# A change to a kernel

A Trainium2 kernel in raw Bass. Each change is traced through the code before it is run; then its result is given, and at the end why.

## The inputs

From the reference program:

~~~python
kernel_name = 'mk_perceiver_d1_seqx_r2_a02c39'
~~~

The reference program's inputs, by name, type and shape:

~~~text
x: float32 [32, 32, 512]
ctx_1024: float32 [32, 257, 512]
mask_BxS2_bf1: bool [32, 257]
L0_xattn_Wq: float32 [512, 512]
L0_xattn_bq: float32 [512]
L0_xattn_Wkv: float32 [512, 1024]
L0_xattn_bkv: float32 [1024]
L0_xattn_Wo: float32 [512, 512]
L0_xattn_bo: float32 [512]
L0_attn_c_attn_kernel: float32 [1536, 512]
L0_attn_c_attn_bias: float32 [1536]
L0_attn_c_proj_kernel: float32 [512, 512]
L0_attn_c_proj_bias: float32 [512]
L0_ffn_gate_w: float32 [8, 512]
L0_ffn_gate_b: float32 [8]
L0_ffn_expert_w: float32 [8, 512, 512]
L0_ffn_expert_b: float32 [8, 512]
~~~

## The kernel

This version passes the check below. Parts that the changes do not touch are left out, as marked.

~~~python
from contextlib import ExitStack
import numpy as np
import concourse.bass as bass
from concourse import mybir
F32 = mybir.dt.float32
F32R = mybir.dt.float32r
U8 = mybir.dt.uint8
U32 = mybir.dt.uint32
I32 = mybir.dt.int32
ALU = mybir.AluOpType
ACT = mybir.ActivationFunctionType
AX = mybir.AxisListType
P = 128
B, S, D, LK = 32, 32, 512, 257
H, HD = 16, 32
KC = D // P
G = H // 4
TILES = B * S // P
BT = P // S
NE = 8
LKP = LK + 1
EPS = 1e-5
X_SCALE = 64.0 ** -0.5
BLOW = 8.0
A_SCALE = float(np.float32(1.0) / np.sqrt(np.float32(HD)))
WK, WQ, WV, WO, AQ, AK, AV, AP_, E0 = range(9)
SLOT = (0, 1, 2, 3, 1, 0, 2, 3)
R_BQ, R_BV, R_BO, R_AQ, R_AK, R_AV, R_AP = range(7)
C_ID = 0
C_COSK = C_ID + P
C_SINK = C_COSK + LKP
C_COSQ = C_SINK + LKP
C_SINQ = C_COSQ + HD // 2
C_HMX = C_SINQ + HD // 2
C_HMS = C_HMX + 4
C_CAUSAL = C_HMS + 4
C_EYE = C_CAUSAL + S
C_SAME = C_EYE + S
C_ALL = C_SAME + P
SLOTS = 2 * B * S // P + NE - 1
AHEAD = 4
LAST_ROUND = (SLOTS - AHEAD + 1) // AHEAD
POOL_EXPERTS = range(2, 7)
R_BEFORE = 0
R_ONES = R_BEFORE + P
R_IOTA = R_ONES + P
R_TILE = R_IOTA + P
R_UPTO = R_TILE + NE
R_TOKEN = R_UPTO + NE * NE
R_SPARE = R_TOKEN + TILES
R_ALL = R_SPARE + 1
# ... lines 52 to 64 left out
    def angles(n):
        pos = np.float32(10.0) * (np.arange(n, dtype=np.float32) / np.float32(n))
        return (pos[:, None] * inv).astype(np.float32).astype(np.float64)
# ... lines 68 to 82 left out
def perceiver(nc, x_in, ctx_in, ctx_last_in, mask_in, w_in, bias_in, bias_cols_in, gate_w_in, gate_b_in,
              expert_b_in, const_in, route_in, out):
    with ExitStack() as top:
        def sem(name):
            return top.enter_context(nc.semaphore(name))
        def sbuf(stack, name, shape, dt=F32):
            return stack.enter_context(nc.sbuf_tensor(name, shape, dt))
# ... lines 90 to 106 left out
        bank = [top.enter_context(nc.psum_tensor(f"bank{i}", [P, 512], F32)) for i in range(4)]
        quad = top.enter_context(nc.psum_tensor("quad", [P, 4, 512], F32))
# ... lines 109 to 126 left out
        def raw_count(n):
            return 16 * (n // 2 + n % 2)
        def ln_dve_stats(dve, n, xt):
            dve.bn_stats(stats[:], xt).then_inc(s_stats, 1)
            dve.wait_ge(s_stats, n + 1)
            dve.memset(tick[:, G:G + 1], 0.0)
            dve.bn_aggr(mv[:], stats[:]).then_inc(s_mv, 1)
            dve.wait_ge(s_mv, n + 1)
            dve.tensor_scalar(vareps[:], mv[:, 1:2], EPS, None, ALU.add).then_inc(s_var, 1)
        def ln_pool(pool, n):
            pool.wait_ge(s_var, n + 1)
            pool.tensor_tensor(rstd[:], vareps[:], neghalf[:], ALU.pow).then_inc(s_rstd, 1)
        with ExitStack() as ph:
            def sb(name, shape, dt=F32):
                return sbuf(ph, name, shape, dt)
# ... lines 142 to 198 left out
                def weight(n):
                    if n == WK + 2:
                        sp.wait_ge(s_wklo, KC)
                    elif n > WK + 2:
                        sp.wait_ge(s_wlo, n - 2)
                    sp.dma_start(wraw[n % 2][:], w_in[n]).then_inc(s_wraw[n % 2], 16)
                def ctx(b, j):
                    sp.dma_start(craw[j % 2][:], ctx_in[b]).then_inc(s_ctx[j % 2], 16)
# ... lines 207 to 222 left out
                def step(t, j, last):
                    b = t * BT + j
                    if not (last and j >= BT - 2):
                        sp.wait_ge(s_clo, b + 1)
                        ctx(b + 2, j)
                def body(t, last=False):
                    for j in range(BT):
                        step(t, j, last)
                body(0)
                weight(AQ)
                weight(AK)
                with sp.Fori(1, TILES - 1) as t:
                    body(t)
                body(TILES - 1, last=True)
                weight(AV)
                for i in range(2):
                    sp.wait_ge(s_clo, B - 1 + i)
                    rows = bias_in[R_AQ + 2 * i:R_AQ + 2 * i + 2, :].partition_broadcast(P)
                    sp.dma_start(craw[i][:].rearrange("p c n -> p (c n)")[:, 0:2 * D].rearrange("p (r n) -> p r n", r=2),
                                 rows).then_inc(s_bias2, 16)
                weight(AP_)
            @block.gpsimd
            def _(pool):
                pool.memset(neghalf[:], -0.5).then_inc(s_zero, 1)
                def k_sin(b):
                    pool.wait_ge(s_kev, (b + 1) * 4)
                    if not (isinstance(b, int) and b == 0):
                        pool.wait_ge(s_kr, b)
                    pool.tensor_tensor(ksin[:], kb[:], sink, ALU.mult).then_inc(s_ksin, 1)
                def p_last(b):
                    pool.wait_ge(s_norm, (b + 1) * G)
                    if not (isinstance(b, int) and b == 0):
                        pool.wait_ge(s_last, b)
                    pool.tensor_tensor(pdiag[:], pr[:, :, LK - 1].unsqueeze(2).to_broadcast([P, G, S]), eye,
                                       ALU.mult).then_inc(s_pdiag, 1)
                def q_blocks(b, t, j):
                    pool.wait_ge(s_qt, t + 1)
                    if not (isinstance(b, int) and b < 2):
                        pool.wait_ge(s_sc, (b - 1) * G)
                    q = qt[:, :, j * S:(j + 1) * S].unsqueeze(2).to_broadcast([P, G, 4, S])
                    pool.tensor_tensor(qbd[j % 2][:].rearrange("p g (h q) -> p g h q", h=4), q, hmx,
                                       ALU.mult).then_inc(s_qbd, 1)
                pool.wait_ge(s_const, 16)
                ln_pool(pool, 0)
                k_sin(0)
                q_blocks(0, 0, 0)
                def wo_lo():
                    pool.wait_ge(s_whi, WO)
                    pool.wait_ge(s_wlo, WO - 1)
                    pool.tensor_tensor(wlo[WO][:], wraw[WO % 2][:], whi[WO][:].bitcast(F32),
                                       ALU.subtract).then_inc(s_wlo, 1)
                def body(t, last=False):
                    for j in range(BT):
                        if not (last and j == BT - 1):
                            if j < BT - 1:
                                q_blocks(t * BT + j + 1, t, j + 1)
                            else:
                                q_blocks(t * BT + BT, t + 1, 0)
                            k_sin(t * BT + j + 1)
                        p_last(t * BT + j)
                        if j == 0:
                            ln_pool(pool, t + 1)
                        if j == 0 and isinstance(t, int) and t == 0:
                            wo_lo()
                body(0)
                with pool.Fori(1, TILES - 1) as t:
                    body(t)
                body(TILES - 1, last=True)
                ln_pool(pool, TILES + 1)
            @block.scalar
            def _(act):
                def w_hi(n):
                    act.wait_ge(s_wraw[n % 2], raw_count(n))
                    act.activation(whi[SLOT[n]][:], wraw[n % 2][:], ACT.Copy).then_inc(s_whi, 1)
                def ctx_hi_at(t, j2):
                    b = t * BT + j2
                    act.wait_ge(s_ctx[j2 % 2], (t * 2 + j2 // 2 + 1) * 16)
                    if not (isinstance(b, int) and b < 2):
                        act.wait_ge(s_proj, (b - 1) * 6)
                    act.activation(chi[j2 % 2][:], craw[j2 % 2][:], ACT.Copy).then_inc(s_chi, 1)
                def k_evac(b, m):
                    act.wait_ge(s_proj, b * 6 + m + 1)
                    if m == 0 and not (isinstance(b, int) and b == 0):
                        act.wait_ge(s_kcos, b)
                        act.wait_ge(s_ksin, b)
                    act.activation(kb[:, m, :], proj[m % 3][:, 0:LKP], ACT.Identity,
                                   bias=bias_cols[:, m:m + 1]).then_inc(s_kev, 1)
                def exp(b, g):
                    n = b * G + g
                    act.wait_ge(s_sm, n + 1)
                    if not (isinstance(b, int) and b == 0):
                        act.wait_ge(s_ptp, n - G + 1)
                        if g == 0:
                            act.wait_ge(s_pdiag, b)
                    act.activation(pr[:, g, 0:LK], sm[g % 2][:], ACT.Exp, bias=nmax[:, g:g + 1], scale=-1.0,
                                   accum_out=rsum[:, g:g + 1]).then_inc(s_exp, 1)
                def pt_evac(b, g):
                    n = b * G + g
                    act.wait_ge(s_ptp, n + 1)
                    if not (isinstance(b, int) and n < 2):
                        act.wait_ge(s_av, n - 1)
                    act.activation(pt[g % 2][:], ptp[:, 0:2 * P], ACT.Copy).then_inc(s_pt, 1)
                def o_hi(b, t, j):
                    act.wait_ge(s_osum, b + 1)
                    if j == 0 and not (isinstance(t, int) and t == 0):
                        act.wait_ge(s_wo, t)
                    act.activation(othi[:, :, j * S:(j + 1) * S], osum[:], ACT.Copy).then_inc(s_ohi, 1)
                def mask_bias(b, j):
                    if not (isinstance(b, int) and b < 2):
                        act.wait_ge(s_sm, (b - 1) * G)
                    act.activation(mb[j % 2][:], maskb8[:, b, :], ACT.Copy, bias=-3e38, scale=3e38).then_inc(s_mb, 1)
                def xt_hi(t):
                    act.wait_ge(s_xtp, t + 1)
                    if not (isinstance(t, int) and t == 0):
                        act.wait_ge(s_qmm, t)
                    act.activation(xthi[:], extra.rearrange("p (c n) -> p c n", c=KC), ACT.Copy).then_inc(s_xthi, 1)
                def qt_evac(t):
                    act.wait_ge(s_qtp, t + 1)
                    if not (isinstance(t, int) and t == 0):
                        act.wait_ge(s_qbd, t * BT)
                    act.activation(qt[:], extra.rearrange("p (g n) -> p g n", g=G), ACT.Copy).then_inc(s_qt, 1)
                ctx_hi_at(0, 0)
                for c in range(KC):
                    act.wait_ge(s_wk[c], 16)
                    act.activation(whi[WK][:, c, :], wraw[0][:, c, :], ACT.Copy).then_inc(s_wkhi, 1)
                act.wait_ge(s_biask, 16)
                k_evac(0, 0)
                w_hi(WQ)
                for m in range(1, 4):
                    k_evac(0, m)
                xt_hi(0)
                act.wait_ge(s_clast, 16)
                act.activation(chi[1][:, :, 0:B], craw[1][:, :, 0:B], ACT.Copy).then_inc(s_clhi, 1)
                w_hi(WV)
                act.wait_ge(s_vl, 1)
                ctx_hi_at(0, 1)
                w_hi(WO)
                qt_evac(0)
                act.wait_ge(s_maskin, 16)
                mask_bias(0, 0)
                def body(t, last=False):
                    for j in range(BT):
                        b = t * BT + j
                        more = not (last and j == BT - 1)
                        if more:
                            k_evac(b + 1, 0)
                        if j == 3 and not last:
                            qt_evac(t + 1)
                        if j == 1:
                            xt_hi(t + 1)
                        exp(b, 0)
                        if not (j == 0 and isinstance(t, int) and t == 0):
                            o_hi(b - 1, t if j > 0 else t - 1, (j + BT - 1) % BT)
                        if more:
                            k_evac(b + 1, 1)
                        exp(b, 1)
                        if last and j == 3:
                            act.wait_ge(s_proj, B * 6)
                            w_hi(AV)
                        if more:
                            k_evac(b + 1, 2)
                        pt_evac(b, 0)
                        exp(b, 2)
                        if more:
                            k_evac(b + 1, 3)
                            mask_bias(b + 1, j + 1)
                        pt_evac(b, 1)
                        exp(b, 3)
                        if last and j == 2:
                            act.wait_ge(s_proj, B * 6 - 2)
                            w_hi(AK)
                        if not (last and j >= BT - 2):
                            ctx_hi_at(t, j + 2)
                        pt_evac(b, 2)
                        pt_evac(b, 3)
                        if last and j == 0:
                            act.wait_ge(s_qmm, TILES)
                            w_hi(AQ)
                body(0)
                with act.Fori(1, TILES - 1) as t:
                    body(t)
                body(TILES - 1, last=True)
                o_hi(B - 1, TILES - 1, BT - 1)
            @block.vector
            def _(dve):
                def w_lo(n):
                    dve.wait_ge(s_whi, n)
                    dve.tensor_tensor(wlo[SLOT[n]][:], wraw[n % 2][:], whi[SLOT[n]][:].bitcast(F32),
                                      ALU.subtract).then_inc(s_wlo, 1)
                def ctx_lo(b, j):
                    dve.wait_ge(s_chi, b + 1)
                    dve.tensor_tensor(clo[j % 2][:], craw[j % 2][:], chi[j % 2][:].bitcast(F32),
                                      ALU.subtract).then_inc(s_clo, 1)
                def ln(t, xt):
                    ln_dve_stats(dve, t, xt)
                    dve.wait_ge(s_rstd, t + 1)
                    if not (isinstance(t, int) and t == 0):
                        dve.wait_ge(s_xtp, t)
                    dve.tensor_scalar(xn[:], xt, mv[:, 0:1], rstd[:, 0:1], ALU.subtract,
                                      ALU.mult).then_inc(s_xn, 1)
                def xt_lo(t):
                    dve.wait_ge(s_xthi, t + 1)
                    dve.tensor_tensor(xtlo[:], extra.rearrange("p (c n) -> p c n", c=KC), xthi[:].bitcast(F32),
                                      ALU.subtract).then_inc(s_xtlo, 1)
                def q_rope(t):
                    dve.wait_ge(s_qmm, t + 1)
                    if not (isinstance(t, int) and t == 0):
                        dve.wait_ge(s_qtp, t)
                    dve.tensor_tensor(qb[:], extra, bias[:, R_BQ, :], ALU.add).then_inc(s_qb, 1)
                    dve.wait_ge(s_qb, t + 1)
                    qv = qb[:].rearrange("p (a i) -> p a i", i=16)
                    dve.tensor_tensor(qcos[:].rearrange("p (a i) -> p a i", i=16), qv, cosq, ALU.mult)
                    dve.tensor_tensor(qsin[:].rearrange("p (a i) -> p a i", i=16), qv, sinq,
                                      ALU.mult).then_inc(s_qcos, 1)
                    dve.wait_ge(s_qcos, t + 1)
                    ev, od = slice(0, D // 2), slice(D // 2, D)
                    dve.tensor_tensor(qr[:, :, 0:64], qcos[:, ev].rearrange("p (g n) -> p g n", g=G),
                                      qsin[:, od].rearrange("p (g n) -> p g n", g=G), ALU.subtract)
                    dve.tensor_tensor(qr[:, :, 64:128], qsin[:, ev].rearrange("p (g n) -> p g n", g=G),
                                      qcos[:, od].rearrange("p (g n) -> p g n", g=G), ALU.add).then_inc(s_qr, 1)
                def k_cos(b):
                    dve.wait_ge(s_kev, (b + 1) * 4)
                    dve.tensor_tensor(kcos[:], kb[:], cosk, ALU.mult).then_inc(s_kcos, 1)
                def k_rotate(b, j):
                    dve.wait_ge(s_kcos, b + 1)
                    dve.wait_ge(s_ksin, b + 1)
                    if not (isinstance(b, int) and b < 2):
                        dve.wait_ge(s_sc, (b - 1) * G)
                    pairs = kr[j % 2][:].rearrange("p (a two) n -> p a two n", two=2)
                    for half in range(2):
                        rows = slice(half * 64, half * 64 + 64)
                        dve.tensor_tensor(pairs[0:64, :, half, :], kcos[rows, 0:2, :], ksin[rows, 2:4, :], ALU.subtract)
                        last = dve.tensor_tensor(pairs[64:128, :, half, :], ksin[rows, 0:2, :], kcos[rows, 2:4, :], ALU.add)
                    last.then_inc(s_kr, 1)
                def v_evac(b, j, c):
                    dve.wait_ge(s_proj, b * 6 + 4 + c + 1)
                    if c == 0 and not (isinstance(b, int) and b < 2):
                        dve.wait_ge(s_av, (b - 1) * G)
                    dve.tensor_tensor(v[j % 2][:, c, :], proj[(4 + c) % 3][:], bias[:, R_BV, :],
                                      ALU.add).then_inc(s_vev, 1)
                def masked(b, j, g):
                    n = b * G + g
                    dve.wait_ge(s_sc, n + 1)
                    if g == 0:
                        dve.wait_ge(s_mb, b + 1)
                    if not (isinstance(b, int) and n < 2):
                        dve.wait_ge(s_exp, n - 1)
                    dve.memset(tick[:, g:g + 1], 0.0)
                    dve.tensor_tensor_reduce(sm[g % 2][:], score[g % 2][:, 0:LK], mb[j % 2][:], -BLOW, 3.4e38,
                                             ALU.add, ALU.min, nmax[:, g:g + 1]).then_inc(s_sm, 1)
                def norm(b, g):
                    n = b * G + g
                    dve.wait_ge(s_exp, n + 1)
                    dve.reciprocal(rinv[:, g:g + 1], rsum[:, g:g + 1]).then_inc(s_rinv, 1)
                    dve.wait_ge(s_rinv, n + 1)
                    dve.tensor_scalar(pr[:, g, 0:LK], pr[:, g, 0:LK], rinv[:, g:g + 1], None,
                                      ALU.mult).then_inc(s_norm, 1)
                def o_sum(b):
                    dve.wait_ge(s_last, b + 1)
                    dve.tensor_tensor(olast[:], plast.rearrange("p (g q) -> p g q", g=G),
                                      vlast[:, :, b].unsqueeze(2).to_broadcast([P, G, S]), ALU.mult).then_inc(s_olast, 1)
                    dve.wait_ge(s_olast, b + 1)
                    dve.tensor_tensor(osum[:], av.rearrange("p (g q) -> p g q", g=G), olast[:], ALU.add).then_inc(s_osum, 1)
                def o_lo(b, j):
                    dve.wait_ge(s_ohi, b + 1)
                    dve.tensor_tensor(otlo[:, :, j * S:(j + 1) * S], osum[:],
                                      othi[:, :, j * S:(j + 1) * S].bitcast(F32), ALU.subtract).then_inc(s_olo, 1)
                def add_out(t):
                    dve.wait_ge(s_wo, t + 1)
                    dve.tensor_tensor(x[:, t, :], extra, x[:, t, :], ALU.add).then_inc(s_xwo, 1)
                    dve.wait_ge(s_xwo, t + 1)
                    dve.tensor_tensor(x[:, t, :], x[:, t, :], bias[:, R_BO, :], ALU.add).then_inc(s_xb, 1)
                ctx_lo(0, 0)
                for c in range(KC):
                    dve.wait_ge(s_wkhi, c + 1)
                    dve.tensor_tensor(wlo[WK][:, c, :], wraw[0][:, c, :], whi[WK][:, c, :].bitcast(F32),
                                      ALU.subtract).then_inc(s_wklo, 1)
                dve.wait_ge(s_x0, 16)
                dve.wait_ge(s_zero, 1)
                ln(0, x[:, 0, :])
                w_lo(WQ)
                dve.wait_ge(s_const, 16)
                xt_lo(0)
                k_cos(0)
                dve.wait_ge(s_clhi, 1)
                dve.tensor_tensor(clo[1][:, :, 0:B], craw[1][:, :, 0:B], chi[1][:, :, 0:B].bitcast(F32),
                                  ALU.subtract).then_inc(s_cllo, 1)
                w_lo(WV)
                dve.wait_ge(s_bias, 16)
                q_rope(0)
                dve.wait_ge(s_vl, 1)
                dve.wait_ge(s_biask, 16)
                dve.tensor_tensor(vlast[:], ptp[:, 0:G * B].rearrange("p (g b) -> p g b", g=G),
                                  bias_cols[:, 4:4 + G].unsqueeze(2).to_broadcast([P, G, B]), ALU.add).then_inc(s_vlsb, 1)
                ctx_lo(1, 1)
                k_rotate(0, 0)
                v_evac(0, 0, 0)
                v_evac(0, 0, 1)
                dve.wait_ge(s_x, 16 * (TILES - 1))
                def body(t, first=False, last=False):
                    for j in range(BT):
                        b = t * BT + j
                        more = not (last and j == BT - 1)
                        if j == 1:
                            xt_lo(t + 1)
                        masked(b, j, 0)
                        if not (first and j == 0):
                            o_sum(b - 1)
                        masked(b, j, 1)
# ... lines 532 to 556 left out
                        if last and j == 0:
                            w_lo(AQ)
                        if last and j == 2:
                            w_lo(AK)
                        if last and j == 3:
                            ln(TILES + 1, x[:, 1, :])
                body(0, first=True)
                with dve.Fori(1, TILES - 1) as t:
                    body(t)
                body(TILES - 1, last=True)
                o_sum(B - 1)
                o_lo(B - 1, BT - 1)
                add_out(TILES - 1)
            @block.tensor
            def _(pe):
                def xn_transposed(t):
                    pe.wait_ge(s_xn, t + 1)
                    if not (isinstance(t, int) and t == 0):
                        pe.wait_ge(s_qt, t)
                    if not (isinstance(t, int) and t <= 1):
                        pe.wait_ge(s_xwo, t - 1)
                    for c in range(KC):
                        last = pe.transpose(extra[:, c * P:(c + 1) * P], xn[:, c * P:(c + 1) * P], ident)
                    last.then_inc(s_xtp, 1)
                def q_product(t):
                    pe.wait_ge(s_xtlo, t + 1)
                    mm3(pe, extra, lambda c: xthi[:, c, :], lambda c: xtlo[:, c, :],
                        lambda c: whi[WQ][:, c, :], lambda c: wlo[WQ][:, c, :]).then_inc(s_qmm, 1)
                def q_transposed(t):
                    pe.wait_ge(s_qr, t + 1)
                    for g in range(G):
                        last = pe.transpose(extra[:, g * P:(g + 1) * P], qr[:, g, :], ident)
                    last.then_inc(s_qtp, 1)
                def wk_chunk(c):
                    pe.wait_ge(s_wklo, c + 1)
                def k_product(b, j, m):
                    if m == 0:
                        pe.wait_ge(s_clo, b + 1)
                    if not (isinstance(b, int) and b == 0 and m < 3):
                        if m == 0:
                            pe.wait_ge(s_kev, b * 4)
                        elif m < 3:
                            pe.wait_ge(s_vev, b * 2 - 2 + m)
                        else:
                            pe.wait_ge(s_kev, b * 4 + 1)
                    mm3(pe, proj[m % 3][:, 0:LKP],
                        lambda c: whi[WK][:, c, m * P:(m + 1) * P], lambda c: wlo[WK][:, c, m * P:(m + 1) * P],
                        lambda c: chi[j % 2][:, c, :], lambda c: clo[j % 2][:, c, :],
                        before=wk_chunk if isinstance(b, int) and b == 0 and m == 0 else None).then_inc(s_proj, 1)
                def v_product(b, j, u, part):
                    psum = proj[(4 + u) % 3][:]
                    if part == 0:
                        pe.wait_ge(s_kev, b * 4 + 2 + u)
                    for c in (0, 1) if part == 0 else (2, 3):
                        hi, lo = (a[j % 2][:, c, u * P:(u + 1) * P] for a in (chi, clo))
                        pe.matmul(psum, hi, whi[WV][:, c, :], start=(c == 0), stop=False)
                        pe.matmul(psum, hi, wlo[WV][:, c, :], start=False, stop=False)
                        last = pe.matmul(psum, lo, whi[WV][:, c, :], start=False, stop=(c == KC - 1))
                    if part == 1:
                        last.then_inc(s_proj, 1)
                def scores(b, j, g):
                    n = b * G + g
                    if g == 0:
                        pe.wait_ge(s_kr, b + 1)
                        pe.wait_ge(s_qbd, b + 1)
                    if not (isinstance(b, int) and n < 2):
                        pe.wait_ge(s_sm, n - 1)
                    pe.matmul(score[g % 2][:, 0:LK], qbd[j % 2][:, g, :], kr[j % 2][:, g, 0:LK],
                              start=True, stop=True).then_inc(s_sc, 1)
                def probs_transposed(b, g):
                    n = b * G + g
                    pe.wait_ge(s_norm, n + 1)
                    if not (isinstance(b, int) and n == 0):
                        pe.wait_ge(s_pt, n)
                    for c in range(2):
                        last = pe.transpose(ptp[:, c * P:(c + 1) * P], pr[:, g, c * P:(c + 1) * P], ident)
                    last.then_inc(s_ptp, 1)
                def attend(b, t, j, g):
                    n = b * G + g
                    pe.wait_ge(s_pt, n + 1)
                    if g == 0:
                        pe.wait_ge(s_vev, b * 2 + 2)
                        if not (isinstance(b, int) and b == 0):
                            pe.wait_ge(s_osum, b)
                    for c in range(2):
                        for h in range(4):
                            cols = slice(h * HD, h * HD + HD)
                            last = pe.matmul(av[cols, g * S:(g + 1) * S],
                                             v[j % 2][:, c, g * P + h * HD:g * P + h * HD + HD],
                                             pt[g % 2][:, c * P + h * S:c * P + h * S + S], start=(c == 0), stop=(c == 1))
                    last.then_inc(s_av, 1)
                def last_spread(b):
                    pe.wait_ge(s_pdiag, b + 1)
                    pe.matmul(plast, const[:, C_SAME:C_SAME + P], pdiag[:].rearrange("p g q -> p (g q)"),
                              start=True, stop=True).then_inc(s_last, 1)
                def self_product(u):
                    if u == 0:
                        pe.wait_ge(s_xtlo, TILES + 1)
                    pe.wait_ge(s_wlo, AQ + u)
                    if u == 0:
                        pe.wait_ge(s_kev, B * 4)
                    else:
                        pe.wait_ge(s_vev, B * 2 - 2 + u)
                    w = SLOT[AQ + u]
                    mm3(pe, bank[u][:], lambda c: xthi[:, c, :], lambda c: xtlo[:, c, :],
                        lambda c: whi[w][:, c, :], lambda c: wlo[w][:, c, :]).then_inc((s_qp, s_kp, s_vp)[u], 1)
                def out_product(t):
                    pe.wait_ge(s_olo, t * BT + BT)
                    if isinstance(t, int) and t == TILES - 1:
                        pe.wait_ge(s_xtlo, TILES + 1)
                    else:
                        pe.wait_ge(s_qt, t + 2)
                    pe.wait_ge(s_wlo, WO)
                    mm3(pe, extra, lambda c: othi[:, c, :], lambda c: otlo[:, c, :],
                        lambda c: whi[WO][:, c, :], lambda c: wlo[WO][:, c, :]).then_inc(s_wo, 1)
                for m in range(4):
                    k_product(0, 0, m)
                pe.wait_ge(s_const, 16)
                xn_transposed(0)
                pe.wait_ge(s_wlo, WQ)
                q_product(0)
                pe.wait_ge(s_wlo, WV)
                pe.wait_ge(s_cllo, 1)
                for g in range(G):
                    last = mm3(pe, ptp[:, g * B:(g + 1) * B],
                               lambda c: whi[WV][:, c, g * P:(g + 1) * P], lambda c: wlo[WV][:, c, g * P:(g + 1) * P],
                               lambda c: chi[1][:, c, 0:B], lambda c: clo[1][:, c, 0:B])
                last.then_inc(s_vl, 1)
                v_product(0, 0, 0, 0)
                v_product(0, 0, 0, 1)
                q_transposed(0)
                v_product(0, 0, 1, 0)
                v_product(0, 0, 1, 1)
                pe.wait_ge(s_vlsb, 1)
                def body(t, first=False, last=False):
                    for j in range(BT):
                        b = t * BT + j
                        more = not (last and j == BT - 1)
                        if more:
                            k_product(b + 1, j + 1, 0)
                        scores(b, j, 0)
                        if not (first and j == 0):
                            last_spread(b - 1)
                        if j == 1:
                            xn_transposed(t + 1)
                        if j == 3 and not last:
                            q_transposed(t + 1)
                        if more:
                            k_product(b + 1, j + 1, 1)
                        scores(b, j, 1)
                        if more:
                            k_product(b + 1, j + 1, 2)
                        else:
                            self_product(0)
                        probs_transposed(b, 0)
                        if j == 0 and not first:
                            out_product(t - 1)
                        scores(b, j, 2)
                        if more:
                            k_product(b + 1, j + 1, 3)
                        probs_transposed(b, 1)
                        scores(b, j, 3)
                        if more:
                            v_product(b + 1, j + 1, 0, 0)
                        else:
                            self_product(1)
                        attend(b, t, j, 0)
                        if more:
                            v_product(b + 1, j + 1, 0, 1)
                        probs_transposed(b, 2)
                        attend(b, t, j, 1)
                        if more:
                            v_product(b + 1, j + 1, 1, 0)
                        probs_transposed(b, 3)
                        attend(b, t, j, 2)
                        if more:
                            v_product(b + 1, j + 1, 1, 1)
                        if j == 1 and not last:
                            q_product(t + 1)
                        attend(b, t, j, 3)
                body(0, first=True)
                with pe.Fori(1, TILES - 1) as t:
                    body(t)
                body(TILES - 1, last=True)
                last_spread(B - 1)
                self_product(2)
                out_product(TILES - 1)
        with ExitStack() as ph:
            def sb(name, shape, dt=F32):
                return sbuf(ph, name, shape, dt)
            bias = [craw[r // 2][:].rearrange("p c n -> p (c n)")[:, r % 2 * D:(r % 2 + 1) * D] for r in range(4)]
            qkv = [sb(f"{n}_self", [P, D]) for n in "qkv"]
            qt = sb("qt2", [P, H, S])
            kt = sb("kt2", [P, H, S])
            kbd = sb("kbd", [P, H, P])
            pbd = wraw[0][:].rearrange("p c (h n) -> p (c h) n", n=P)
            sm = sb("sm2", [P, G * BT, S])
            smax = sb("smax2", [P, G * BT])
            ssum = sb("ssum2", [P, G * BT])
            sinv = sb("sinv2", [P, G * BT])
            othi = sb("othi2", [P, G, P], F32R)
            otlo = sb("otlo2", [P, G, P], F32R)
            stats3 = sb("stats3", [P, 6])
            mv3 = sb("mv3", [P, 2])
            vareps3 = sb("vareps3", [P, 1])
            rstd3 = sb("rstd3", [P, 1])
            xn3 = sb("xn3", [P, D])
            expert_lo = sb("expert_lo", [P, NE, KC, D], F32R)
            route_c = wraw[0][:].rearrange("p c n -> p (c n)")[:, 0:R_ALL]
            gate_w = sb("gate_w", [P, KC, NE])
            x3t = sb("x3t", [P, KC, P])
            gate_b = sb("gate_b", [P, NE])
            expert_b = sm[0:NE].rearrange("p a k -> p (a k)")
            logits = sb("logits", [P, TILES, NE])
            top8 = sb("top8", [P, TILES, 8])
            idx8 = sb("idx8", [P, TILES, 8], U32)
            expert_of = sb("expert_of", [P, SLOTS], I32)
            gather_row = sb("gather_row", [P, SLOTS], U32)
            add_row = sb("add_row", [P, SLOTS], U32)
            gather_at = [sb(f"gather_at{i}", [P, 1], U32) for i in range(AHEAD)]
            add_at = [sb(f"add_at{i}", [P, 1], U32) for i in range(2)]
            pool_tick = sb("pool_tick", [1, 8])
            used = [R_ALL, 0]
            def carve(*shape, raw=1):
                n = int(np.prod(shape))
                a = wraw[raw][:].rearrange("p c n -> p (c n)")[:, used[raw]:used[raw] + n]
                used[raw] += n
                return a.rearrange("p (a b) -> p a b", b=shape[1]) if len(shape) == 2 else a
            gap, gexp, gden = (carve(TILES, raw=0) for _ in range(3))
            gtop = carve(TILES, 2, raw=0)
            gates = carve(TILES, NE, raw=0)
            slot_gate = carve(SLOTS, raw=0)
            spare = carve(SLOTS, raw=0)
            K2 = 2 * TILES
            chosen = carve(K2, NE)
            kept = carve(TILES + 1, NE)
            prod = carve(K2, NE)
            rank, place, tile_of, whole = carve(K2), carve(K2), carve(K2), carve(K2)
            more = carve(NE, NE)
            tiles, upto, start = carve(NE), carve(NE, NE), carve(NE)
            cum = carve(NE)
            past = carve(SLOTS, NE)
            expert_f = carve(SLOTS)
            in_tile = carve(K2, SLOTS)
            payload = carve(K2, 2 * SLOTS)
            at_place = kbd
            gates_t = [qkv[0][0:NE, :], qkv[1][0:NE, :]]
            xg = [qkv[2], x3t[:].rearrange("p c n -> p (c n)"), xn, xn3]
            expert_raw = expert_lo[:].bitcast(F32)
            expert_hi = wparts
            eyhi, eylo = [xthi, othi], [xtlo, otlo]
            ysb = [qt[:].rearrange("p h q -> p (h q)"), kt[:].rearrange("p h k -> p (h k)")]
            (s_gw, s_gb, s_eb, s_qsb, s_ksb, s_vsb,
             s_qt, s_kt, s_kbd, s_sc, s_causal, s_max, s_msub, s_exp, s_sum, s_sinv, s_norm, s_ptp, s_pbd, s_av, s_ohi,
             s_olo, s_cp, s_xpb, s_xo) = (sem(n) for n in (
                 "gate_w_in", "gate_b_in", "expert_b_in", "self_q_in_sbuf", "self_k_in_sbuf",
                 "self_v_in_sbuf", "self_q_by_batch_d", "self_k_by_batch_d", "self_k_blocks_done", "self_scores_done",
                 "self_scores_masked", "self_max_done", "self_less_max", "self_exp_done", "self_sum_done",
                 "self_sum_inverted", "self_probs_normed", "self_probs_t_done", "self_probs_blocks_done",
                 "self_attn_done",
                 "self_attn_hi_done", "self_attn_lo_done", "self_out_proj_done", "self_x_with_bias",
                 "self_x_with_out_proj"))
            (s_stats3, s_mv3, s_var3, s_rstd3, s_xn3, s_x3t, s_x3d, s_ntp, s_lgp, s_lg, s_ew, s_route_c, s_padded) = (
                sem(n) for n in (
                    "ffn_ln_stats_done", "ffn_ln_mv_done", "ffn_ln_var_done", "ffn_ln_rstd_done", "ffn_ln_xn_done",
                    "ffn_xn_t_in_sbuf", "ffn_xn_stored", "ffn_xn_t_done", "logits_done", "logits_in_sbuf",
                    "expert_weights_in", "route_constants_in", "kept_padded"))
            (s_top, s_idx, s_rt, s_gexp, s_kept, s_rank, s_placed, s_quotient, s_at_place, s_gates, s_gtp, s_gt, s_bias, s_xbias,
             s_payload, s_table, s_experts, s_rows, s_init) = (sem(n) for n in (
                 "top_found", "top_index_found", "route_steps", "gate_exp_done", "kept_done", "ranks_done",
                 "places_done", "quotients_done", "place_onehots_done", "gates_done", "gates_t_done", "gates_t_in_sbuf",
                 "expert_bias_done", "x_with_expert_bias", "payload_done", "slot_table_done", "slot_experts_done",
                 "slot_rows_done", "out_initialised"))
            s_gather = [sem(f"slot_tokens_in{i}") for i in range(AHEAD)]
            (s_gcopy, s_acopy, s_ext, s_exhi, s_exlo, s_ewhi, s_ewlo, s_ewlo_pool, s_y, s_yev, s_add) = (sem(n) for n in (
                "gather_rows_copied", "add_rows_copied", "slot_t_done", "slot_t_hi_done", "slot_t_lo_done",
                "expert_hi_done", "expert_lo_by_dve", "expert_lo_by_pool", "slot_products_done", "slot_outputs_in_sbuf",
                "slot_outputs_added"))
            x3_d = nc.dram_tensor("ffn_xn_scratch", [B * S, D], F32, kind="Internal").ap()
            causal = const[:, C_CAUSAL:C_CAUSAL + S].unsqueeze(1).to_broadcast([P, G * BT, S])
            def over_k(a):
                return a.unsqueeze(2).to_broadcast([P, G * BT, S])
            def first(t):
                return isinstance(t, int) and t == 0
            ring = [bank[i][:] for i in range(4)] + [quad[:, i, :] for i in range(4)]
            b_q, b_k, b_v, b_xt, b_score, b_av, b_cp, b_x3 = ring
            block = ph.enter_context(nc.Block())
            @block.sync
            def _(sp):
                sp.dma_start(gate_w[:], gate_w_in).then_inc(s_gw, 16)
                sp.dma_start(gate_b[:], gate_b_in.unsqueeze(0).partition_broadcast(P)).then_inc(s_gb, 16)
                for e in range(NE):
                    sp.dma_start(expert_raw[:, e, :, :], w_in[E0 + e]).then_inc(s_ew, 16)
                def store_xn3(t):
                    sp.wait_ge(s_xn3, t + 1)
                    sp.dma_start(x3_d[bass.ds(t * P, P), :], xn3[:]).then_inc(s_x3d, 16)
                with sp.Fori(0, TILES - 1) as t:
                    store_xn3(t)
                sp.wait_ge(s_ptp, TILES)
                sp.dma_start(expert_b, expert_b_in).then_inc(s_eb, 16)
                sp.wait_ge(s_av, TILES)
                sp.dma_start(route_c, route_in).then_inc(s_route_c, 16)
                store_xn3(TILES - 1)
                for t in range(TILES):
                    sp.wait_ge(s_xbias, t + 1)
                    sp.dma_start(out[t * P:(t + 1) * P, :], x[:, t, :]).then_inc(s_init, 16)
# ... lines 863 to 868 left out
                def less_max(t):
                    pool.wait_ge(s_max, t + 1)
                    pool.tensor_tensor(sm[:], sm[:], over_k(smax[:]), ALU.subtract).then_inc(s_msub, 1)
                def norm(t):
                    pool.wait_ge(s_sinv, t + 1)
                    pool.tensor_tensor(sm[:], sm[:], over_k(sinv[:]), ALU.mult).then_inc(s_norm, 1)
                def ffn_ln(t):
                    pool.wait_ge(s_var3, t + 1)
                    pool.tensor_tensor(rstd3[:], vareps3[:], neghalf[:], ALU.pow).then_inc(s_rstd3, 1)
                def proj_bias(t):
                    pool.wait_ge(s_xn, TILES + t + 1)
                    pool.tensor_tensor(x[:, t, :], x[:, t, :], bias[R_AP - R_AQ], ALU.add).then_inc(s_xpb, 1)
                def proj_lo():
                    pool.wait_ge(s_whi, AP_)
                    pool.wait_ge(s_wlo, AP_ - 1)
                    pool.tensor_tensor(wlo[SLOT[AP_]][:], wraw[AP_ % 2][:], whi[SLOT[AP_]][:].bitcast(F32),
                                       ALU.subtract).then_inc(s_wlo, 1)
# ... lines 886 to 905 left out
                def expert_lo_part(e):
                    pool.wait_ge(s_ewhi, e + 1)
                    pool.tensor_tensor(expert_lo[:, e, :, :], expert_raw[:, e, :, :],
                                       expert_hi[:, e, :, :].bitcast(F32), ALU.subtract).then_inc(s_ewlo_pool, 1)
# ... lines 910 to 913 left out
                def tick(cell):
                    pool.tensor_tensor(pool_tick[:, cell:cell + 1], pool_tick[:, 7:8], pool_tick[:, 7:8], ALU.add)
# ... lines 916 to 940 left out
                def expert_step(i, r):
                    gather(i + AHEAD - 1, (r + AHEAD - 1) % AHEAD)
                    add(i, r % 2)
# ... lines 944 to 955 left out
                def w_hi(n, slot, raw, uses):
                    act.wait_ge(s_wraw[raw], uses)
                    act.activation(whi[slot][:], wraw[raw][:], ACT.Copy).then_inc(s_whi, 1)
                def xt_hi(t):
                    act.wait_ge(s_xtp, TILES + t + 1)
                    act.wait_ge(s_vp, t)
                    act.activation(xthi[:], b_xt.rearrange("p (c n) -> p c n", c=KC), ACT.Copy).then_inc(s_xthi, 1)
                def blocks(dst, src):
                    for b in range(BT):
                        last = act.activation(dst[:].rearrange("p h (b n) -> p h b n", b=BT)[:, :, b, :], src, ACT.Copy,
                                              scale=const[:, C_HMS + b:C_HMS + b + 1])
                    return last
                def k_blocks(t):
                    act.wait_ge(s_kt, t + 1)
                    if not first(t):
                        act.wait_ge(s_sc, t)
                    blocks(kbd, kt[:]).then_inc(s_kbd, 1)
                def p_blocks(t):
                    act.wait_ge(s_ptp, t + 1)
                    if not first(t):
                        act.wait_ge(s_av, t)
                    blocks(pbd, b_xt.rearrange("p (h q) -> p h q", h=H)).then_inc(s_pbd, 1)
                def exp(t):
                    act.wait_ge(s_msub, t + 1)
                    act.activation(sm[:], sm[:], ACT.Exp, scale=A_SCALE).then_inc(s_exp, 1)
                def o_hi(t):
                    act.wait_ge(s_av, t + 1)
                    if not first(t):
                        act.wait_ge(s_cp, t)
                    act.activation(othi[:], b_av.rearrange("p (g n) -> p g n", g=G), ACT.Copy).then_inc(s_ohi, 1)
                def x3_evac(t):
                    act.wait_ge(s_ntp, t + 1)
                    if not first(t):
                        act.wait_ge(s_lgp, t)
                    act.activation(x3t[:], b_x3.rearrange("p (c n) -> p c n", c=KC), ACT.Copy).then_inc(s_x3t, 1)
# ... lines 991 to 1012 left out
                def expert_hi_part(e):
                    act.activation(expert_hi[:, e, :, :], expert_raw[:, e, :, :], ACT.Copy).then_inc(s_ewhi, 1)
# ... lines 1015 to 1030 left out
                def slot_hi(i, r):
                    act.wait_ge(s_ext, i + 1)
                    act.activation(eyhi[r][:], (b_q, b_k)[r].rearrange("p (c n) -> p c n", c=KC),
                                   ACT.Copy).then_inc(s_exhi, 1)
                def gated(i, r):
                    act.wait_ge(s_y, i + 1)
                    if not (isinstance(i, int) and i < 2):
                        act.wait_ge(s_add, (i - 1) * 16)
                    act.activation(ysb[r][:], (b_x3, b_cp)[r], ACT.Copy,
                                   scale=slot_gate[:, bass.ds(i, 1)]).then_inc(s_yev, 1)
                slot_hi(0, 0)
                act.wait_ge(s_rows, 3)
                def expert_step(i, r):
                    slot_hi(i + 1, 1 - r)
                    gated(i, r)
# ... lines 1046 to 1052 left out
            def _(dve):
                def ln_apply(t):
                    dve.wait_ge(s_rstd, TILES + t + 1)
                    dve.wait_ge(s_xtp, TILES + t)
                    dve.tensor_scalar(xn[:], x[:, t, :], mv[:, 0:1], rstd[:, 0:1], ALU.subtract,
                                      ALU.mult).then_inc(s_xn, 1)
# ... lines 1059 to 1067 left out
                def ffn_ln_apply(t):
                    dve.wait_ge(s_rstd3, t + 1)
                    if not first(t):
                        dve.wait_ge(s_ntp, t)
                        dve.wait_ge(s_x3d, t * 16)
                    dve.tensor_scalar(xn3[:], x[:, t, :], mv3[:, 0:1], rstd3[:, 0:1], ALU.subtract,
                                      ALU.mult).then_inc(s_xn3, 1)
                def xt_lo(t):
                    dve.wait_ge(s_xthi, TILES + t + 1)
                    dve.tensor_tensor(xtlo[:], b_xt.rearrange("p (c n) -> p c n", c=KC), xthi[:].bitcast(F32),
                                      ALU.subtract).then_inc(s_xtlo, 1)
                def evac(t, u):
                    dve.wait_ge((s_qp, s_kp, s_vp)[u], t + 1)
                    if not first(t):
                        dve.wait_ge((s_qt, s_kt, s_av)[u], t)
                    dve.tensor_tensor(qkv[u][:], (b_q, b_k, b_v)[u], bias[u],
                                      ALU.add).then_inc((s_qsb, s_ksb, s_vsb)[u], 1)
                def q_by_batch(t):
                    dve.wait_ge(s_qsb, t + 1)
                    if not first(t):
                        dve.wait_ge(s_sc, t)
                    dve.transpose(qt[:].rearrange("p h q -> p (h q)"), qkv[0][:]).then_inc(s_qt, 1)
                def k_by_batch(t):
                    dve.wait_ge(s_ksb, t + 1)
                    if not first(t):
                        dve.wait_ge(s_kbd, t)
                    dve.transpose(kt[:].rearrange("p h k -> p (h k)"), qkv[1][:]).then_inc(s_kt, 1)
# ... lines 1095 to 1102 left out
                def inverse_sum(t):
                    dve.wait_ge(s_exp, t + 1)
                    dve.tensor_reduce(ssum[:], sm[:], AX.X, ALU.add).then_inc(s_sum, 1)
                    dve.wait_ge(s_sum, t + 1)
                    dve.reciprocal(sinv[:], ssum[:]).then_inc(s_sinv, 1)
                def o_lo(t):
                    dve.wait_ge(s_ohi, t + 1)
                    dve.tensor_tensor(otlo[:], b_av.rearrange("p (g n) -> p g n", g=G), othi[:].bitcast(F32),
                                      ALU.subtract).then_inc(s_olo, 1)
                def add_out(t):
                    dve.wait_ge(s_cp, t + 1)
                    dve.wait_ge(s_xpb, t + 1)
                    dve.tensor_tensor(x[:, t, :], b_cp, x[:, t, :], ALU.add).then_inc(s_xo, 1)
                def logits_evac(t):
                    dve.wait_ge(s_lgp, t + 1)
                    dve.tensor_tensor(logits[:, t, :], b_x3[:, 0:NE], gate_b[:], ALU.add).then_inc(s_lg, 1)
# ... lines 1119 to 1153 left out
                T = TILES - 1
                def top(t):
                    dve.wait_ge(s_lg, t + 1)
                    dve.max(top8[:, t, :], logits[:, t, :]).then_inc(s_top, 1)
                    dve.wait_ge(s_top, t + 1)
                    dve.max_index(idx8[:, t, :], top8[:, t, :], logits[:, t, :]).then_inc(s_idx, 1)
# ... lines 1160 to 1167 left out
                def expert_lo_part(e):
                    dve.wait_ge(s_ewhi, e + 1)
                    dve.tensor_tensor(expert_lo[:, e, :, :], expert_raw[:, e, :, :],
                                      expert_hi[:, e, :, :].bitcast(F32), ALU.subtract).then_inc(s_ewlo, 1)
# ... lines 1172 to 1180 left out
                def rc(at, n):
                    return route_c[:, at:at + n]
# ... lines 1183 to 1266 left out
                def slot_lo(i, r):
                    dve.wait_ge(s_exhi, i + 1)
                    dve.tensor_tensor(eylo[r][:], (b_q, b_k)[r].rearrange("p (c n) -> p c n", c=KC),
                                      eyhi[r][:].bitcast(F32), ALU.subtract).then_inc(s_exlo, 1)
                def expert_bias(t):
                    dve.wait_ge(s_bias, t + 1)
                    dve.tensor_tensor(x[:, t, :], (b_v, b_xt, b_score, b_av)[t % 4], x[:, t, :],
                                      ALU.add).then_inc(s_xbias, 1)
# ... lines 1275 to 1281 left out
            def _(pe):
                def four_transposes(dst, src):
                    for c in range(KC):
                        last = pe.transpose(dst[:, c * P:(c + 1) * P], src[:, c * P:(c + 1) * P], ident)
                    return last
                def xn_transposed(t):
                    pe.wait_ge(s_xn, TILES + t + 1)
                    if not (isinstance(t, int) and t <= 1):
                        pe.wait_ge(s_pbd, t - 1)
                    four_transposes(b_xt, xn).then_inc(s_xtp, 1)
# ... lines 1292 to 1298 left out
                def scores(t):
                    pe.wait_ge(s_kbd, t + 1)
                    pe.wait_ge(s_qt, t + 1)
                    if not first(t):
                        pe.wait_ge(s_causal, t)
                    for h in range(H):
                        rows, cols = slice(h % 4 * S, h % 4 * S + S), slice(h // 4 * P, h // 4 * P + P)
                        last = pe.matmul(b_score[rows, cols], qt[:, h, :], kbd[:, h, :], start=True, stop=True)
                    last.then_inc(s_sc, 1)
                def probs_transposed(t):
                    pe.wait_ge(s_norm, t + 1)
                    four_transposes(b_xt, sm[:].rearrange("p a k -> p (a k)")).then_inc(s_ptp, 1)
# ... lines 1311 to 1320 left out
                def out_product(t):
                    pe.wait_ge(s_olo, t + 1)
                    if first(t):
                        pe.wait_ge(s_wlo, AP_)
                    else:
                        pe.wait_ge(s_xo, t)
                    mm3(pe, b_cp, lambda c: othi[:, c, :], lambda c: otlo[:, c, :],
                        lambda c: whi[3][:, c, :], lambda c: wlo[3][:, c, :]).then_inc(s_cp, 1)
                def x3_transposed(t):
                    pe.wait_ge(s_xn3, t + 1)
                    if not first(t):
                        pe.wait_ge(s_lg, t)
                    four_transposes(b_x3, xn3).then_inc(s_ntp, 1)
# ... lines 1334 to 1341 left out
                def body(t, depth=2, last=False):
                    qkv_product(t, 0)
                    if depth >= 2:
                        probs_transposed(t - 1)
                    qkv_product(t, 1)
                    if depth == 1:
                        scores(t - 1)
                    qkv_product(t, 2)
                    if depth == 1:
                        probs_transposed(t - 1)
                    attend(t - 1)
                    scores(t)
# ... lines 1354 to 1366 left out
                T = TILES - 1
                probs_transposed(T)
                x3_transposed(T - 1)
                attend(T)
# ... lines 1371 to 1374 left out
                def rc(at, n):
                    return route_c[:, at:at + n]
# ... lines 1377 to 1391 left out
                def bias_product(t):
                    if t >= 4:
                        pe.wait_ge(s_xbias, t - 3)
                    pe.matmul((b_v, b_xt, b_score, b_av)[t % 4], gates_t[t // 4][:, t % 4 * P:(t % 4 + 1) * P], expert_b,
                              start=True, stop=True).then_inc(s_bias, 1)
# ... lines 1397 to 1408 left out
                def slot_transposed(i, r, g):
                    pe.wait_ge(s_gather[r], (g + 1) * 16)
                    if not (isinstance(i, int) and i < 2):
                        pe.wait_ge(s_exlo, i - 1)
                    four_transposes((b_q, b_k)[r % 2], xg[r]).then_inc(s_ext, 1)
# ... lines 1414 to 1425 left out
                def expert_step(i, r, g):
                    slot_transposed(i + 1, (r + 1) % AHEAD, g + (r + 1) // AHEAD)
                    slot_product(i, r % 2)
# ... lines 1429 to 1438 left out
def kernel(**inputs):
# ... lines 1440 to 1444 left out
    def chunks(w):
        return w.reshape(KC, P, -1).transpose(1, 0, 2)
    def even_odd(w):
        return w.reshape(-1, H, HD // 2, 2).transpose(0, 3, 1, 2).reshape(w.shape)
# ... lines 1449 to 1473 left out
    args = [nc.dram_tensor(k, v.shape, _mybir.dt.from_np(v.dtype), kind="ExternalInput").ap() for k, v in arrays.items()]
    out = nc.dram_tensor("out_dram", [B * S + P, D], _mybir.dt.float32, kind="ExternalOutput").ap()
# ... lines 1476 to 1479 left out
~~~

## The check

Each version is built for the chip and then run in the instruction-level simulator with its race detector on. The run must end, and the outputs must be finite and agree with the reference within bounds. A version can fail by a data race, a semaphore race, a deadlock, NaN or inf, wrong values, a read of memory that it has not written, or a refusal by the build. The simulator fills memory that was never written with NaN and refuses most reads of bytes that still belong to an earlier tile. The race detector takes semaphore waits and drains, with what follows from them, as order. Queue order serves between TensorE's matmuls and transposes, except in the row-tile case below; on another engine it does not order a compute instruction's write after an earlier compute instruction's read, whatever the distance. It also counts as data races, when nothing orders them, two engines on one PSUM bank and 32-partition quadrant, reads included; two matmuls from different row tiles of one tiling mode into one bank and quadrant; and two Pool instructions in which different Q7 cores both read or both write the same 16 partitions, the cores being counted from each operand's start partition. A wait on an engine's compute instruction covers its earlier compute instructions. Most reads of SBUF or PSUM bytes last written under another tensor's name are refused, padding included.

## Change 1, to the kernel above

~~~diff
--- before.py
+++ after.py
@@ -699,8 +699,6 @@
                             last_spread(b - 1)
                         if j == 1:
                             xn_transposed(t + 1)
-                        if j == 3 and not last:
-                            q_transposed(t + 1)
                         if more:
                             k_product(b + 1, j + 1, 1)
                         scores(b, j, 1)
@@ -708,12 +706,17 @@
                             k_product(b + 1, j + 1, 2)
                         else:
                             self_product(0)
-                        probs_transposed(b, 0)
+                        if j != 1:
+                            probs_transposed(b, 0)
                         if j == 0 and not first:
                             out_product(t - 1)
                         scores(b, j, 2)
+                        if j == 3 and not last:
+                            q_transposed(t + 1)
                         if more:
                             k_product(b + 1, j + 1, 3)
+                        if j == 1:
+                            probs_transposed(b, 0)
                         probs_transposed(b, 1)
                         scores(b, j, 3)
                         if more:
~~~

### Trace

1. The diff, hunk by hunk, all on the TensorE queue in phase one's `body`.
   - Hunk 1: removes `if j == 3 and not last: q_transposed(t + 1)` from between `xn_transposed` and `k_product(b + 1, j + 1, 1)`. It reads `qr`, writes `extra`, waits `s_qr` and increments `s_qtp`.
   - Hunk 2a: `probs_transposed(b, 0)` keeps its place only for j != 1. It reads `pr`, writes `ptp`, waits `s_norm` and `s_pt`, and increments `s_ptp`.
   - Hunk 2b: `q_transposed(t + 1)` at j == 3 now follows `scores(b, j, 2)`.
   - Hunk 2c: at j == 1, `probs_transposed(b, 0)` follows `k_product(b + 1, j + 1, 3)` and precedes `probs_transposed(b, 1)`.

2. The j == 1 move: does anything between the old and the new place need `s_ptp`? Take b = 1. `scores(1, 1, 2)` has n = 6 and waits `s_sm` >= 5, which is `masked(1, 1, 0)`. That waits `s_sc` >= 5, `s_mb` >= 2 and `s_exp` >= 3, all from earlier work. `k_product(2, 2, 3)` waits `s_kev` >= 9, which is `k_evac(2, 0)`. On ScalarE it precedes `exp(1, 0)`. No circle arises from these two.

3. ScalarE at j == 1: `pt_evac(1, 0)` waits `s_ptp` >= 5. Ahead of it stand `k_evac(2, 0)`, `xt_hi(1)`, `exp(1, 0)`, `o_hi`, `k_evac(2, 1)`, `exp(1, 1)` and `k_evac(2, 2)`. The last needs `s_proj` >= 15, given by product m = 2, still before the moved transposes. `probs_transposed(1, 1)` then waits `s_pt` >= 5 from `pt_evac(1, 0)`, after the moved call. The order of `s_ptp` increments stays g = 0, 1, 2, 3, so its counts keep their meaning.

4. Memory at j == 1: `score[0]` is rewritten only after `s_sm` >= 5 shows its reader done. `proj[0]` is rewritten only after `s_kev` >= 9. `ptp` is rewritten under `s_pt` >= n. These waits travel inside the functions, so the move loses none of them. DVE lines 532 to 556 are left out, so where `norm` and `v_evac` stand among the others is not shown. `norm(b, 0)` itself waits only for `s_exp` and `s_rinv`; what stands ahead of it on VectorE is not shown.

5. The j == 3 move: who waits for `s_qtp` meanwhile? Take body(0), j = 3, b = 3. ScalarE's order is
   `if more: k_evac(b + 1, 0)`, then `if j == 3 and not last: qt_evac(t + 1)`, then `exp(b, 0)`.
   `qt_evac(1)` waits `act.wait_ge(s_qtp, t + 1)` with t = 1, so `s_qtp` >= 2. Value 1 came from `q_transposed(0)` in the prologue. Value 2 can come only from the moved `q_transposed(1)`, the sole incrementer being that function.

6. What stands before `q_transposed(1)` on TensorE now? k_product(4, 0), scores(3, 0), last_spread(2), k_product(4, 1), scores(3, 1), k_product(4, 2), `probs_transposed(3, 0)`, scores(3, 2), then `q_transposed(1)`. Since j = 3 satisfies `if j != 1`, the transposes of g = 0 remain ahead. They wait `pe.wait_ge(s_norm, n + 1)` with n = 12, so `s_norm` >= 13.

7. Can `s_norm` reach 13 without ScalarE advancing? `norm(3, 0)` begins with `dve.wait_ge(s_exp, n + 1)`, so `s_exp` >= 13. The twelve earlier values are the exps of b = 0, 1, 2. The thirteenth is `exp(3, 0)`, which on ScalarE's stream stands behind `qt_evac(1)`. The Trainium skill's PSUM page gives ScalarE's queue as strict FIFO, so `exp(3, 0)` cannot overtake the blocked wait. A different norm cannot supply the count either: each needs `s_exp` above its own n, so twelve exps permit only twelve norms.

8. The circle is therefore closed: `qt_evac(1)` needs `q_transposed(1)`, which is behind `probs_transposed(3, 0)`, which needs `norm(3, 0)`, which needs `exp(3, 0)`, which is behind `qt_evac(1)`. TensorE reorders only weight loads, and matmuls stay in program order. In the old order, `q_transposed(1)` stood before k_product(4, 1) and `probs_transposed(3, 0)`, needing only `s_qr` >= 2, so the circle was absent.

9. Does the omitted DVE part offer an escape? Its order cannot create the missing `exp(3, 0)`; `s_exp` is incremented in this phase only by ScalarE's `exp`. The last body has `not last` false and no `qt_evac`, but ScalarE never gets beyond t = 0, j = 3.

10. Could a race be met earlier, in j = 0 to 2? j = 0 and j = 2 are unaltered. In j = 1, step 4 found each rewrite covered by its own wait. The fault in step 8 occurs on every schedule, in the first trip. The forecast is a deadlock, with ScalarE held on `s_qtp` and TensorE on `s_norm`.

Verdict before the run: it deadlocks (chance of passing: 2 in 100).

### Result

The version deadlocked.

~~~text
DeadlockException: Deadlock detected!
simulate(): machine quiescent with 8 timeline(s) still parked — deadlock:
  Core 0: ACT waits for PE, PE waits for DVE, DVE waits for ACT.
  The program has branches, so an instruction said to be still to come may never run.
  Core 0: ACT is stuck at I-462 (EventSemaphore, just before kernel.py:343): q_t_done (Sem167) is 1 and must be >= 2. PE I-2560 (Matmult, kernel.py:588) would add 1, but comes 7 instructions after I-2551, where PE is stuck; 1 more instruction would add to it.
  Core 0: PE is stuck at I-2551 (EventSemaphore, just before kernel.py:632): probs_normed (Sem154) is 12 and must be >= 13. DVE I-1246 (TensorScalarPtr, kernel.py:478) would add 1, but comes 2 instructions after I-1242, where DVE is stuck; 35 more instructions would add to it.
  Core 0: DVE is stuck at I-1242 (TensorTensor, kernel.py:488): attn_hi_done (Sem158) is 2 and must be >= 3. ACT I-469 (Activation, kernel.py:329) would add 1, but comes 4 instructions after I-462, where ACT is stuck; 9 more instructions would add to it.
  Core 0: SP is stuck at I-6289 (FusedRegOps, just before kernel.py:206): ctx_lo_done (Sem141) is 5 and must be >= 6. DVE I-1280 (TensorTensor, kernel.py:414) would add 1, but comes 25 instructions after I-1242, where DVE is stuck; 6 more instructions would add to it.
  Core 0: PL is stuck at I-185 (EventSemaphore, just before kernel.py:263): q_t_in_sbuf (Sem168) is 1 and must be >= 2. ACT I-463 (Activation, kernel.py:343) would add 1, but comes
~~~

## Trying a fix

Steps 5 to 8 found it: q_t_done stays 1 for ScalarE's `qt_evac(1)`, probs_normed stays 12 for `probs_transposed(3, 0)`. The message adds DVE waiting for attn_hi_done 3, from `o_hi`, also behind `qt_evac(1)`. The evacuation must follow `pt_evac(b, 0)`, matching the moved transposes.

~~~diff
--- before.py
+++ after.py
@@ -367,6 +367,4 @@
                         if more:
                             k_evac(b + 1, 0)
-                        if j == 3 and not last:
-                            qt_evac(t + 1)
                         if j == 1:
                             xt_hi(t + 1)
@@ -383,4 +381,6 @@
                             k_evac(b + 1, 2)
                         pt_evac(b, 0)
+                        if j == 3 and not last:
+                            qt_evac(t + 1)
                         exp(b, 2)
                         if more:
~~~

`exp(b, 0)` and `o_hi` now precede the wait on `s_qtp`. After `pt_evac(b, 0)`, only `scores(b, j, 2)` stands before `q_transposed`, and it needs `masked(b, j, 0)`. The later `s_qt` delays Pool's `q_blocks`, but its following `k_sin` needs `k_evac(b + 1, 3)` anyway, still later on ScalarE. Accesses to `extra` and `qt` keep their waits. The left-out DVE lines are the remaining, small risk. Chance of passing: 93 in 100.

The patched version passed the check.

The pass confirms that moving the evacuation clears the circle, in every trip of `body`; on a chip it was not run. It cures the fault, with both moves of the change kept. One correction: "must follow `pt_evac(b, 0)`" is too strict. By the counts and the message, following `exp(b, 0)` and `o_hi(b - 1)` is enough, though that placement was not run. The try also left unmentioned that `q_transposed` waits for `s_qr`, from `q_rope`, whose call in the body lies in left-out lines. Given up is the early `qt` copy: Pool's `q_blocks` for the next tile now depends on a later ScalarE instruction. The j == 1 move was not tested alone.

## Why change 1 failed

A wait may stand early on one in-order queue only while the work ahead of its producer needs nothing queued behind that wait. The order comes from the code's counts, with strict FIFO for ScalarE from the Trainium skill's PSUM page. Before the change the early `qt_evac` was safe because `q_transposed` stood ahead of `probs_transposed(b, 0)`.

A chip would hang too: these are real semaphore waits, and the Trainium skill's page on debugging hangs names an unsatisfiable set of waits as a usual cause.

The trace in hindsight. Steps 5 to 8 decided it, and they hold, down to the values of both counts.

Step 7 closed the circle through `norm(3, 0)` waiting on `s_exp`. The run parked VectorE slightly earlier, in `o_lo(2)` on `s_ohi`, a call whose position lies in left-out lines. Both edges lead to ScalarE instructions behind `qt_evac(1)`.

Step 9 rightly held that the unseen VectorE order offers no escape. The failing run got past j = 1 of the first trip, which agrees with steps 2 to 4 there. The patched version ran that placement in the later trips as well and passed.

To carry over. When a producer is moved later on one in-order queue, list what now stands ahead of it and trace whether any of that needs work queued behind the producer's consumer on another engine. Here the `s_qtp` producer moved past a wait on `s_norm`, while its ScalarE consumer stayed ahead of the exp that feeds the norm.
